# A change to a kernel

A Trainium2 kernel in raw Bass. Each change is traced through the code before it is run; then its result is given, and at the end why.

## The inputs

From the reference program:

~~~python
kernel_name = 'mk_adj_resnorm_d2_adj_r2_2e3fe5'
~~~

The reference program's inputs, by name, type and shape:

~~~text
x: float32 [5120, 64]
adj: float32 [5120, 5120]
L0_gnn_W_u: float32 [64, 64]
L0_gnn_diag_u: float32 [2048]
L0_gnn_par_u: float32 [2]
L0_gnn_W_i: float32 [64, 64]
L0_gnn_diag_i: float32 [3072]
L0_gnn_par_i: float32 [2]
L0_gnn_ln_gamma: float32 [64]
L0_gnn_ln_beta: float32 [64]
L1_gnn_weights: float32 [4, 64, 64]
L1_gnn_bias: float32 [64]
~~~

## The kernel

This version passes the check below. Parts that the changes do not touch are left out, as marked.

~~~python
import numpy as np
import concourse.bass as bass
import concourse.mybir as mybir
from concourse.alu_op_type import AluOpType as ALU
F32 = mybir.dt.float32
ACT = mybir.ActivationFunctionType
N, D = 5120, 64
USERS = 2048
P = 128
BLK = 512
# ... lines 11 to 17 stand in the diff
LO, HI = slice(0, D), slice(D, 2 * D)
def unit_of(s, i):
    return NB * s + (i if s % 2 == 0 else NB - 1 - i)
def row_of(u):
    return u // NB, (u % NB if (u // NB) % 2 == 0 else NB - 1 - u % NB)
UNITS = 4 * NB
def row_blocks(s, i):
    if s == 0 and i < PLAIN:
        return ([("single", j, LO, -1) for j in range(i, PLAIN)]
                + [("pair", j, None, unit_of(0, j)) for j in range(i)])
    if s == 0:
        return ([("pair", j, None, unit_of(0, j)) for j in range(PLAIN)]
                + [("single", j, HI, unit_of(0, j)) for j in range(PLAIN, i)])
    if s == 1:
        return ([("single", i, HI, unit_of(0, i))]
                + [("pair", j, None, unit_of(1, j)) for j in range(NB - 1, i, -1)])
# ... lines 34 to 40 stand in the diff
    return j == NB - 1
def dve_sums(u):
    return row_of(u) != (3, 0)
def act_sums(u):
    s, i = row_of(u)
    return {0: i >= PLAIN, 1: i < PLAIN + 1, 2: True, 3: True}[s]
def act_saves(u):
    return row_of(u)[0] < 3 and has("pair", u)
def dve_saves(u):
    s, i = row_of(u)
    return s == 0 and i > PLAIN
# ... lines 52 to 63 stand in the diff
    def link(self, ins):
        self.n += 1
        ins.then_inc(self.sem, 1)
        self.eng.wait_ge(self.sem, self.base + self.n)
def projections_in(u):
    if u == 2 * NB:
        return [u - 2, u - 1]
    if u == UNITS:
        return [u - 2, u - 1]
    return [u - 2] if NB <= u - 2 < 2 * NB - 2 or 3 * NB <= u - 2 else []
def build(nc, a_nat, a_tr, x, xT, w_u, w_i, diag, par_u, par_i, gamma, beta, bias, weights, out):
    from contextlib import ExitStack
    ctx = ExitStack()
    with ctx:
        def sb(name, shape):
            return ctx.enter_context(nc.sbuf_tensor(name, shape, F32))
        def sem(name):
            return ctx.enter_context(nc.semaphore(name))
        ring = sb("ring", [P, RING, SUB, BLK])
        kept = sb("kept", [P, NB, SUB, BLK])
        ops = sb("ops", [P, TILES, 2 * D])
        acc = sb("acc", [P, TILES, D])
        save = sb("save", [P, NB, BLK])
# ... lines 87 to 107 stand in the diff
        plain_used = sem("plain_used")
        fused_done = sem("fused_done")
        turned_a, turned_d = sem("turned_a"), sem("turned_d")
        kept_a, kept_d = sem("kept_a"), sem("kept_d")
        col_out = sem("col_out")
        col_turned = sem("col_turned")
        col_ready = sem("col_ready")
        h_done = sem("h_done")
        h_saved = sem("h_saved")
        blocks_used = sem("blocks_used")
        row_done = sem("row_done")
        sum_a, sum_d = sem("sum_a"), sem("sum_d")
        saved_a, saved_d = sem("saved_a"), sem("saved_d")
        row_turned = sem("row_turned")
        row_ready = sem("row_ready")
        pair_turned = sem("pair_turned")
        feat_ready = sem("feat_ready")
        proj_done = sem("proj_done")
        proj_used = sem("proj_used")
        var_ready, rstd_ready = sem("var_ready"), sem("rstd_ready")
        dve_step = sem("dve_step")
# ... lines 129 to 183 stand in the diff
                for a in range(SUB):
                    ins = nc.tensor.matmul(bank[into][LO if a % 2 == 0 else HI, :], lhs(a), rhs(a),
                                           start=first and a < 2, stop=last and a >= 2)
                return ins
            def transposes(into, src):
# ... lines 189 to 266 stand in the diff
                    pe.wait_ge(row_ready, u + 1)
# ... lines 268 to 279 stand in the diff
                if w:
                    pe.wait_ge(feat_ready, w)
                else:
                    pe.wait_ge(kept_a, EACH * ALL_H)
# ... lines 284 to 311 stand in the diff
                        pe.wait_ge(sum_d, upto(dve_sums, v))
                        pe.wait_ge(saved_a, upto(act_saves, v))
# ... lines 314 to 399 stand in the diff
                    act.wait_ge(pair_turned, w + 1)
                    if w:
                        act.wait_ge(proj_done, w)
# ... lines 403 to 425 stand in the diff
                    elif s == 2:
                        ins = copy(into[HI], single_bank[HI, :])
                    elif i:
                        ins = copy(into[LO], single_bank[LO, :])
                    else:
                        ins = copy(into, single_bank[:, :])
                    ins.then_inc(sum_a, 1)
                if act_saves(u):
                    act.wait_ge(sum_d, upto(dve_sums, u))
                    if upto(act_sums, u):
                        act.wait_ge(sum_a, upto(act_sums, u))
                    if dve_saves(u):
                        ins = copy(save[:, i, :], single_bank[:, :])
                    elif s == 1:
                        ins = copy(save[LO, i, :], pair_bank[LO, :])
# ... lines 441 to 448 stand in the diff
        @block.vector
        def _(dve):
            steps = Steps(dve, dve_step)
# ... lines 452 to 523 stand in the diff
                norms += 1
                for a in range(SUB):
                    ins = nc.vector.bn_stats(stats[:, a, :], src[:, a, :])
                link(ins)
                for a in range(SUB):
                    ins = nc.vector.bn_aggr(mv[:, a, :], stats[:, a, :])
                link(ins)
                nc.vector.tensor_scalar(veps[:, :], mv[:, :, 1], EPS, None, ALU.add).then_inc(var_ready, 1)
                dve.wait_ge(rstd_ready, norms)
                for a in range(SUB):
                    ins = nc.vector.tensor_scalar(to[:, a, :], src[:, a, :], mv[:, a, 0:1], rstd[:, a:a + 1],
                                                  ALU.subtract, ALU.mult)
                return ins
# ... lines 537 to 571 stand in the diff
                        found = (s == 1 and i > 0) or (s == 2 and i < NB - 1) or s == 3
                        first = single_bank[part, :]
                        if found:
                            dve.wait_ge(saved_a, upto(act_saves, unit_of(s - 1, i)))
                            if s == 1 and i > PLAIN:
                                dve.wait_ge(saved_d, upto(dve_saves, unit_of(s - 1, i)))
                    if found:
                        ins = add(into[part], first, save[part, i, :])
                    else:
                        ins = nc.vector.tensor_copy(into[part], first)
                    if has("pair", u) and not (s == 0 and i >= PLAIN):
                        link(ins)
                        ins = add(into[end], pair_bank[end, :], into[end])
                    ins.then_inc(sum_d, 1)
                if dve_saves(u):
# ... lines 587 to 611 stand in the diff
        def _(pool):
            nc.gpsimd.memset(minus_half[:, :], -0.5).then_inc(const_step, 1)
            nc.gpsimd.memset(ident[:, :], 0.0).then_inc(const_step, 1)
# ... lines 615 to 620 stand in the diff
def kernel(x, adj, L0_gnn_W_u, L0_gnn_diag_u, L0_gnn_par_u, L0_gnn_W_i, L0_gnn_diag_i, L0_gnn_par_i,
           L0_gnn_ln_gamma, L0_gnn_ln_beta, L1_gnn_weights, L1_gnn_bias):
    import concourse.bacc as bacc
    from concourse.bass_utils import run_bass_kernel_spmd
    nc = bacc.Bacc("TRN2", target_bir_lowering=False, num_devices=1, dynamic_dma_scratch_size=1024)
    lay = np.ascontiguousarray
    x, adj = np.asarray(x), np.asarray(adj)
    def blocks(m):
        return lay(m.reshape(NB, SUB, P, NB, BLK).transpose(3, 0, 2, 1, 4)).reshape(NB * NB, P, SUB * BLK)
    def by_partition(v):
# ... lines 631 to 637 stand in the diff
        "gamma": lay(L0_gnn_ln_gamma), "beta": lay(L0_gnn_ln_beta),
        "bias": lay(L1_gnn_bias), "weights": lay(L1_gnn_weights),
    }
    t = {name: nc.dram_tensor(name, a.shape, F32, kind="ExternalInput").ap() for name, a in arrays.items()}
    out = nc.dram_tensor("out", (P, TILES, D), F32, kind="ExternalOutput").ap()
# ... lines 643 to 646 left out
~~~

## The check

Each version is built for the chip and then run in the instruction-level simulator with its race detector on. The run must end, and the outputs must be finite and agree with the reference within bounds. A version can fail by a data race, a semaphore race, a deadlock, NaN or inf, wrong values, a read of memory that it has not written, or a refusal by the build. The simulator fills memory that was never written with NaN and refuses most reads of bytes that still belong to an earlier tile.

## Change 1, to the kernel above

~~~diff
--- before.py
+++ after.py
@@ -11,7 +11,7 @@
 SUB = BLK // P
 NB = N // BLK
 TILES = N // P
-FUSED = 4
+FUSED = 3
 PLAIN = NB - FUSED
 RING = NB
 EPS = 1e-5
@@ -34,7 +34,18 @@
     if s == 2:
         return ([("single", i, LO, unit_of(1, i))]
                 + [("pair", j, None, unit_of(2, j)) for j in range(i)])
-    return [("single", j, HI, unit_of(2, j)) for j in range(NB - 1, i - 1, -1)]
+    js = list(range(NB - 1, i - 1, -1))
+    if i == NB - 2:
+        js.reverse()
+    return [("single", j, HI, unit_of(2, j)) for j in js]
+AHEAD = {NB: (NB + 1, NB + 2), 2 * NB: (2 * NB + 1, 2 * NB + 2), 3 * NB: (3 * NB + 1,)}
+EARLY = {u for rows in AHEAD.values() for u in rows}
+def sweep_order():
+    for u in range(UNITS):
+        for v in AHEAD.get(u, ()):
+            yield v, 0
+        for m in range(u in EARLY, len(row_blocks(*row_of(u)))):
+            yield u, m
 def has(kind, u):
     return any(b[0] == kind for b in row_blocks(*row_of(u)))
 def stays(j):
@@ -52,12 +63,19 @@
 def upto(flag, u):
     return sum(flag(v) for v in range(u + 1))
 def projection(u):
-    s, i = row_of(u)
-    return {1: 0, 3: NB}[s] + u % NB
-TURN = 2 * NB
+    return u - NB
+def projections_in(u):
+    if u == 2 * NB:
+        return [u - 2, u - 1]
+    return [u - 2] if NB <= u - 2 < 2 * NB - 2 else []
+LANES = 3
+LAST = PLAIN - 1
+assert PLAIN == 2 * FUSED + 1
 COLS = NB
 ALL_H = FUSED * NB
+ALL_PLAIN = 2 * NB * FUSED
 EACH = SUB // 2
+ZEROED = 2
 class Steps:
     def __init__(self, eng, sem):
         self.eng, self.sem, self.base, self.n = eng, sem, 0, 0
@@ -87,21 +105,32 @@
         sums = sb("sums", [P, 2, BLK])
         tmp = sb("tmp", [P, SUB, D])
         work = sb("work", [P, SUB, D])
-        result = sb("result", [P, SUB, D])
         pfused = sb("pfused", [P, SUB, D])
+        result = pfused
         feat = sb("feat", [P, BLK])
         ident = sb("ident", [P, P])
-        w10_sb, w32_sb = sb("w10_sb", [P, D]), sb("w32_sb", [P, D])
-        wu_sb, wi_sb = sb("wu_sb", [D, D]), sb("wi_sb", [D, D])
+        w_pair = sb("w_pair", [P, 2 * D])
+        w_z = sb("w_z", [P, 2 * D])
+        w_w = sb("w_w", [P, 2 * D])
+        w_ui = sb("w_ui", [P, 2 * D])
         gamma_sb, beta_sb, bias_sb = sb("gamma_sb", [P, D]), sb("beta_sb", [P, D]), sb("bias_sb", [P, D])
         diag_sb, par_sb, coef = sb("diag_sb", [P, TILES]), sb("par_sb", [P, 4]), sb("coef", [P, 2])
         stats, mv = sb("stats", [P, SUB, 6]), sb("mv", [P, SUB, 2])
         veps, rstd, minus_half = sb("veps", [P, SUB]), sb("rstd", [P, SUB]), sb("minus_half", [P, SUB])
-        xT_sb = save[0:D].rearrange("p b c -> p (b c)")
+        xT_sb = save[:, 0:NB // 2, :].rearrange("p b c -> p (b c)")
+        w10_in, w32_in = tmp[:, 0, :], tmp[:, 1, :]
         bank = [ctx.enter_context(nc.psum_tensor(f"bank{n}", [P, BLK], F32)) for n in range(8)]
         PAIR_BANK, TURN_BANK, PROJ_BANK = 4, 6, 7
+        COL_BANK = 3
+        def single_bank_of(u):
+            return (u + 1) % 4
+        def column_sum(lane):
+            return feat[:, :] if lane == 2 else sums[:, lane, :]
         loaded = [sem(f"loaded{n}") for n in range(RING)]
+        xT_in, x_in = sem("xT_in"), sem("x_in")
+        w_in = sem("w_in")
         inputs_in = sem("inputs_in")
+        weights_ready = sem("weights_ready")
         const_step = sem("const_step")
         xw_done = sem("xw_done")
         e_ready = sem("e_ready")
@@ -129,55 +158,61 @@
         result_ready = sem("result_ready")
         stored = sem("stored")
         block = ctx.enter_context(nc.Block())
-        INPUTS = 15
+        INPUTS = 13
         NORMS = 3 * NB
-        def slot_of(b, fused):
-            return (2 * b + (not fused)) % RING
+        GROUPS = TILES // SUB // 2
+        def slot_of(b, lane):
+            return (LANES * b + lane) % RING
+        def loads_of(q, b, lane):
+            return LANES * NB // RING * q + (LANES * b + lane) // RING + 1
+        def plain_count(q, b, lane):
+            return 2 * NB * q + 2 * b + lane
         @block.sync
         def _(sp):
             def load(slot, src):
                 sp.dma_start(ring[:, slot], src).then_inc(loaded[slot], 16)
-            def wait_used(q, b, fused):
-                if fused:
+            def wait_used(q, m):
+                b, lane = m // LANES, m % LANES
+                if lane:
+                    sp.wait_ge(plain_used, plain_count(q, b, lane))
+                else:
                     sp.wait_ge(turned_d, EACH * (NB * q + b + 1))
-                else:
-                    sp.wait_ge(plain_used, NB * q + b + 1)
-            back = RING // 2
             def turn(q, first):
-                for b in range(NB):
-                    for fused in (True, False):
-                        if b >= back:
-                            wait_used(q, b - back, fused)
-                        elif not first:
-                            wait_used(q - 1, b + NB - back, fused)
-                        col = q + PLAIN if fused else q
-                        load(slot_of(b, fused), a_nat[bass.ds(col * NB + b, 1)].rearrange("o p c -> p (o c)")
-                             .rearrange("p (a c) -> p a c", a=SUB))
+                for m in range(LANES * NB):
+                    b, lane = m // LANES, m % LANES
+                    if m >= RING:
+                        wait_used(q, m - RING)
+                    elif not first:
+                        wait_used(q - 1, m + LANES * NB - RING)
+                    col = 2 * q + lane - 1 if lane else q + PLAIN
+                    load(slot_of(b, lane), a_nat[bass.ds(col * NB + b, 1)].rearrange("o p c -> p (o c)")
+                         .rearrange("p (a c) -> p a c", a=SUB))
+            sp.dma_start(xT_sb, xT).then_inc(xT_in, 16)
+            sp.dma_start(acc[:, :, :], x).then_inc(x_in, 16)
             turn(0, True)
             with sp.Fori(1, FUSED) as q:
                 turn(q, False)
-            for c in range(FUSED, PLAIN):
-                for b in range(NB):
-                    if c == FUSED:
-                        wait_used(FUSED - 1, NB - back + b // 2, b % 2 == 0)
-                    else:
-                        wait_used(c - 1, b, False)
-                    load(b, a_nat[c * NB + b].rearrange("p (a c) -> p a c", a=SUB))
+            for b in range(NB):
+                wait_used(FUSED - 1, LANES * NB - RING + b)
+                load(b, a_nat[LAST * NB + b].rearrange("p (a c) -> p a c", a=SUB))
             gone = []
-            for u in range(UNITS):
-                s, i = row_of(u)
-                row = row_blocks(s, i)
-                for m, (kind, j, half, need) in enumerate(row):
-                    if stays(j):
-                        continue
-                    n = len(gone)
-                    if n < RING:
-                        wait_used(PLAIN - 1, n, False)
-                    else:
-                        sp.wait_ge(*gone[n - RING])
-                    load(n % RING, a_tr[i * NB + j].rearrange("p (a c) -> p a c", a=SUB))
-                    done = sum(g[0] is blocks_used for g in gone)
-                    gone.append((row_done, u + 1) if m == len(row) - 1 else (blocks_used, done + 1))
+            counted = 0
+            for u, m in sweep_order():
+                i, row = row_of(u)[1], row_blocks(*row_of(u))
+                j = row[m][1]
+                if stays(j):
+                    continue
+                n = len(gone)
+                if n < RING:
+                    sp.wait_ge(plain_used, ALL_PLAIN + n + 1)
+                else:
+                    sp.wait_ge(*gone[n - RING])
+                load(n % RING, a_tr[i * NB + j].rearrange("p (a c) -> p a c", a=SUB))
+                if m == len(row) - 1:
+                    gone.append((row_done, u + 1))
+                else:
+                    counted += 1
+                    gone.append((blocks_used, counted))
         @block.tensor
         def _(pe):
             def single(into, lhs, rhs, first=True, last=True):
@@ -189,78 +224,72 @@
                 for a in range(SUB):
                     ins = nc.tensor.transpose(bank[into][:, a * P:(a + 1) * P], src(a), ident[:, :])
                 return ins
-            pe.wait_ge(inputs_in, 16 * INPUTS)
-            for g in range(TILES // 8):
-                w = wu_sb if g * 8 * P < USERS else wi_sb
-                for t in range(8):
-                    tile = g * 8 + t
-                    ins = nc.tensor.matmul(bank[g][:, t * D:(t + 1) * D],
-                                           xT_sb[:, tile * P:(tile + 1) * P], w[:, :], start=True, stop=True)
+            pe.wait_ge(xT_in, 16)
+            pe.wait_ge(w_in, 16 * 4)
+            for g in range(GROUPS):
+                if g >= 4:
+                    pe.wait_ge(e_ready, 2 * (g - 3))
+                for a in range(SUB):
+                    t = SUB * g + a
+                    for n, half in enumerate((LO, HI)):
+                        ins = nc.tensor.matmul(bank[2 * (g % 4) + n][:, a * P:(a + 1) * P],
+                                               xT_sb[half, t * P:(t + 1) * P], w_ui[half, :],
+                                               start=True, stop=True)
                 ins.then_inc(xw_done, 1)
-            pe.wait_ge(e_ready, TILES // 8)
+            pe.wait_ge(e_ready, 2 * GROUPS)
             pe.wait_ge(const_step, 3)
             def column_block(b, slot, at, into):
                 pe.wait_ge(loaded[slot], at)
                 return single(into, lambda a: ops[:, SUB * b + a, HI], lambda a: ring[:, slot, a, :],
                               b == 0, b == NB - 1)
-            def turn_column(k, which):
+            def turn_column(k, lane, first):
                 pe.wait_ge(col_out, k + 1)
-                transposes(2 + which, lambda a: sums[:, which, a * P:(a + 1) * P]).then_inc(col_turned, 1)
-            def add_h(q, b, first):
+                if not first:
+                    pe.wait_ge(col_ready, k)
+                transposes(COL_BANK, lambda a: column_sum(lane)[:, a * P:(a + 1) * P]).then_inc(col_turned, 1)
+            def add_h(q, b):
                 if b == 0:
-                    pe.wait_ge(col_ready, 2 * q + 1)
+                    pe.wait_ge(col_ready, LANES * q + 1)
                 pe.wait_ge(kept_a, EACH * (NB * q + b + 1))
                 pe.wait_ge(kept_d, EACH * (NB * q + b + 1))
-                if not (first and b < 2):
-                    pe.wait_ge(h_saved, NB * q + b - 1)
+                pe.wait_ge(h_saved, ZEROED + NB * q + b - 1)
                 single(PAIR_BANK + b % 2, lambda a: pfused[:, a, :],
                        lambda a: kept[:, b, a, :]).then_inc(h_done, 1)
             def turn_block(q, b, slices, first):
                 for k in slices:
                     if not (first and b == 0 and k < 2):
                         pe.wait_ge(kept_d if k % 2 else kept_a, EACH * (NB * q + b) + k // 2)
-                    transposes(TURN_BANK + k % 2, lambda a: ring[:, slot_of(b, True), a, k * P:(k + 1) * P]
+                    transposes(TURN_BANK + k % 2, lambda a: ring[:, slot_of(b, 0), a, k * P:(k + 1) * P]
                                ).then_inc(turned_d if k % 2 else turned_a, 1)
-            def turn(q, nth):
-                first = nth == 0
+            def turn(q, first):
                 for b in range(NB):
-                    at = 16 * (2 * q + 2 * b // RING + 1)
                     if b == 0 and not first:
-                        pe.wait_ge(col_out, 2 * q)
-                    ins = column_block(b, slot_of(b, True), at, 0)
-                    if b == NB - 1:
-                        ins.then_inc(fused_done, 1)
-                    if b and not first:
-                        add_h(q - 1, b - 1, nth == 1)
-                    if b:
-                        turn_block(q, b - 1, (0, 1), first)
-                    column_block(b, slot_of(b, False), at, 1).then_inc(plain_used, 1)
-                    if b == 0 and not first:
-                        turn_column(2 * q - 2, 0)
-                        turn_column(2 * q - 1, 1)
-                    if b:
-                        turn_block(q, b - 1, (2, 3), first)
+                        pe.wait_ge(col_out, LANES * q)
+                    for lane in range(LANES):
+                        ins = column_block(b, slot_of(b, lane), 16 * loads_of(q, b, lane), lane)
+                        if lane:
+                            ins.then_inc(plain_used, 1)
+                        elif b == NB - 1:
+                            ins.then_inc(fused_done, 1)
+                        if b == 0 and not first:
+                            turn_column(LANES * (q - 1) + lane, lane, lane == 0 and isinstance(q, int))
+                        if b and lane == 0 and not first:
+                            add_h(q - 1, b - 1)
+                        if b and lane < 2:
+                            turn_block(q, b - 1, (2 * lane, 2 * lane + 1), first)
                 if not first:
-                    add_h(q - 1, NB - 1, nth == 1)
+                    add_h(q - 1, NB - 1)
                 turn_block(q, NB - 1, range(SUB), first)
-            turn(0, 0)
-            turn(1, 1)
-            with pe.Fori(2, FUSED) as q:
-                turn(q, 2)
-            for c in range(FUSED, PLAIN):
-                k = FUSED + c
-                pe.wait_ge(col_out, k - 1)
-                for b in range(NB):
-                    at = 16 * (2 * FUSED + c - FUSED + 1)
-                    column_block(b, b, at, k % 2).then_inc(plain_used, 1)
-                    if b == 0 and c == FUSED:
-                        turn_column(k - 2, 0)
-                    if b == 0:
-                        turn_column(k - 1, (k - 1) % 2)
-                    if b and c == FUSED:
-                        add_h(FUSED - 1, b - 1, False)
-                if c == FUSED:
-                    add_h(FUSED - 1, NB - 1, False)
+            turn(0, True)
+            with pe.Fori(1, FUSED) as q:
+                turn(q, False)
+            for b in range(NB):
+                column_block(b, b, 16 * (LANES * FUSED + 1), 0).then_inc(plain_used, 1)
+                if b < LANES:
+                    turn_column(LANES * (FUSED - 1) + b, b, False)
+                if b:
+                    add_h(FUSED - 1, b - 1)
+            add_h(FUSED - 1, NB - 1)
             state = {"n": 0, "ready": 0}
             def need_row(u):
                 if u + 1 > state["ready"]:
@@ -268,12 +297,24 @@
                     state["ready"] = u + 1
             def turn_last(u):
                 if u == 0:
-                    return turn_column(COLS - 1, 1)
+                    return turn_column(COLS - 1, 0, False)
                 v = u - 1
+                into = single_bank_of(v)
                 pe.wait_ge(sum_d, upto(dve_sums, v))
-                pe.wait_ge(sum_a, upto(act_sums, v)) if upto(act_sums, v) else None
-                pe.wait_ge(saved_a, upto(act_saves, v)) if upto(act_saves, v) else None
-                transposes(v % 4, lambda a: sums[:, v % 2, a * P:(a + 1) * P]).then_inc(row_turned, 1)
+                if upto(act_sums, v):
+                    pe.wait_ge(sum_a, upto(act_sums, v))
+                if upto(act_saves, v):
+                    pe.wait_ge(saved_a, upto(act_saves, v))
+                if v < 2 * NB:
+                    ins = transposes(into, lambda a: sums[:, v % 2, a * P:(a + 1) * P])
+                else:
+                    if v == 2 * NB:
+                        pe.wait_ge(weights_ready, 3)
+                    for a in range(SUB):
+                        ins = nc.tensor.matmul(bank[into][:, a * P:(a + 1) * P],
+                                               sums[:, v % 2, a * P:(a + 1) * P],
+                                               (w_z if v < 3 * NB else w_w)[:, :], start=True, stop=True)
+                ins.then_inc(row_turned, 1)
             def project_turn(v):
                 w, i = projection(v), row_of(v)[1]
                 need_row(v)
@@ -284,28 +325,35 @@
                 transposes(TURN_BANK, lambda a: ops[:, SUB * i + a, :]).then_inc(pair_turned, 1)
             def project(v):
                 w = projection(v)
-                weights = w10_sb if w < NB else w32_sb
+                if w == 0:
+                    pe.wait_ge(weights_ready, 3)
                 pe.wait_ge(feat_ready, w + 1)
                 if w:
                     pe.wait_ge(proj_used, w)
                 else:
                     pe.wait_ge(kept_d, EACH * ALL_H)
                 for a in range(SUB):
-                    ins = nc.tensor.matmul(bank[PROJ_BANK][:, a * D:(a + 1) * D], feat[:, a * P:(a + 1) * P],
-                                           weights[:, :], start=True, stop=True)
+                    ins = nc.tensor.matmul(bank[PROJ_BANK][:, a * P:(a + 1) * P], feat[:, a * P:(a + 1) * P],
+                                           w_pair[:, :], start=True, stop=True)
                 ins.then_inc(proj_done, 1)
-            for u in range(UNITS):
+            begun, turned, emitted = set(), set(), {}
+            order = list(sweep_order())
+            for n, (u, m) in enumerate(order):
                 s, i = row_of(u)
                 row = row_blocks(s, i)
-                if u >= 4:
-                    need_row(u - 4)
-                elif u < 2:
-                    pe.wait_ge(col_out, COLS - 1 + u)
-                else:
-                    pe.wait_ge(col_ready, COLS - 3 + u)
+                kind, j, half, need = row[m]
+                ahead = u in EARLY and m == 0
                 singles = [m for m, b in enumerate(row) if b[0] == "single"]
                 pairs = [m for m, b in enumerate(row) if b[0] == "pair"]
-                if pairs:
+                if u not in begun:
+                    begun.add(u)
+                    if u >= 4:
+                        need_row(u - 4)
+                    elif u == 2:
+                        pe.wait_ge(col_ready, COLS)
+                    else:
+                        pe.wait_ge(col_out, COLS)
+                if pairs and m == pairs[0]:
                     before = [v for v in range(u) if v % 2 == u % 2 and has("pair", v)]
                     if before:
                         v = before[-1]
@@ -314,86 +362,88 @@
                         if upto(dve_saves, v):
                             pe.wait_ge(saved_d, upto(dve_saves, v))
                     else:
-                        pe.wait_ge(h_saved, ALL_H)
-                turned, project_at = False, None
-                for m, (kind, j, half, need) in enumerate(row):
-                    if not turned and (m == 1 or need == u - 1):
+                        pe.wait_ge(h_saved, ZEROED + ALL_H)
+                project_now = []
+                if not ahead:
+                    if u not in turned and (emitted.get(u) or need == u - 1):
+                        turned.add(u)
                         turn_last(u)
-                        turned = True
-                        todo = projections_in(u)
-                        for v in todo[:-1]:
+                        project_now = projections_in(u)
+                        for v in project_now[:-1]:
                             project_turn(v)
                             project(v)
-                        if todo:
-                            project_turn(todo[-1])
-                            project_at = m
-                    if need >= 0:
-                        need_row(need)
-                    if s == 0 and kind == "single" and half == LO:
-                        pe.wait_ge(col_ready, COLS if j == PLAIN - 1 else COLS - 1)
-                    if stays(j):
-                        block_of = lambda a: kept[:, i, a, :]
-                    else:
-                        slot, times = state["n"] % RING, state["n"] // RING
-                        pe.wait_ge(loaded[slot], 16 * (NB + times + 1))
-                        block_of = lambda a: ring[:, slot, a, :]
-                        state["n"] += 1
-                    if kind == "single":
-                        ins = single(u % 4, lambda a: ops[:, SUB * j + a, half], block_of,
-                                     m == singles[0], m == singles[-1])
-                    else:
-                        for a in range(SUB):
-                            ins = nc.tensor.matmul(bank[PAIR_BANK + u % 2][:, :], ops[:, SUB * j + a, :],
-                                                   block_of(a), start=m == pairs[0] and a == 0,
-                                                   stop=m == pairs[-1] and a == SUB - 1)
-                    if m == len(row) - 1:
-                        ins.then_inc(row_done, 1)
-                    elif not stays(j):
-                        ins.then_inc(blocks_used, 1)
-                    if project_at == m:
-                        project(projections_in(u)[-1])
-                        project_at = None
+                        if project_now:
+                            project_turn(project_now[-1])
+                    emitted[u] = emitted.get(u, 0) + 1
+                if need >= 0:
+                    need_row(need)
+                if s == 0 and kind == "single" and half == LO:
+                    pe.wait_ge(col_ready, COLS if j == LAST else COLS - 1)
+                if stays(j):
+                    block_of = lambda a: kept[:, i, a, :]
+                else:
+                    slot, times = state["n"] % RING, state["n"] // RING
+                    pe.wait_ge(loaded[slot], 16 * (NB + times + 1))
+                    block_of = lambda a: ring[:, slot, a, :]
+                    state["n"] += 1
+                if kind == "single":
+                    ins = single(single_bank_of(u), lambda a: ops[:, SUB * j + a, half], block_of,
+                                 m == singles[0], m == singles[-1])
+                else:
+                    for a in range(SUB):
+                        ins = nc.tensor.matmul(bank[PAIR_BANK + u % 2][:, :], ops[:, SUB * j + a, :],
+                                               block_of(a), start=m == pairs[0] and a == 0,
+                                               stop=m == pairs[-1] and a == SUB - 1)
+                if m == len(row) - 1:
+                    ins.then_inc(row_done, 1)
+                elif not stays(j):
+                    ins.then_inc(blocks_used, 1)
+                if project_now:
+                    project(project_now[-1])
+                if m == len(row) - 1 and u not in turned:
+                    turned.add(u)
+                    turn_last(u)
             turn_last(UNITS)
-            for v in projections_in(UNITS):
-                project_turn(v)
-                project(v)
         @block.scalar
         def _(act):
             def bc(v):
                 return v.partition_broadcast(P)
-            for to, src in ((xT_sb, xT), (wu_sb[:, :], w_u), (wi_sb[:, :], w_i), (acc[:, :, :], x),
-                            (diag_sb[:, 0:USERS // P], diag[0]), (diag_sb[:, USERS // P:], diag[1]),
+            for n, half in enumerate((LO, HI)):
+                act.dma_start(w_ui[half, LO], w_u).then_inc(w_in, 16)
+                act.dma_start(w_ui[half, HI], w_i).then_inc(w_in, 16)
+            for to, src in ((diag_sb[:, 0:USERS // P], diag[0]), (diag_sb[:, USERS // P:], diag[1]),
                             (par_sb[:, 0:2], bc(par_u)), (par_sb[:, 2:4], bc(par_i)),
                             (gamma_sb[:, :], bc(gamma)), (beta_sb[:, :], bc(beta)), (bias_sb[:, :], bc(bias)),
-                            (w10_sb[LO, :], weights[1]), (w10_sb[HI, :], weights[0]),
-                            (w32_sb[LO, :], weights[3]), (w32_sb[HI, :], weights[2])):
+                            (w10_in[LO], weights[1]), (w10_in[HI], weights[0]),
+                            (w32_in[LO], weights[3]), (w32_in[HI], weights[2])):
                 act.dma_start(to, src).then_inc(inputs_in, 16)
+            for to, w in ((w_z, 2), (w_w, 3)):
+                act.dma_start(to[:, HI], weights[w].unsqueeze(0).to_broadcast([2, D, D])).then_inc(inputs_in, 16)
             def copy(to, src):
                 return nc.scalar.activation(to, src, ACT.Copy)
-            def column_out(k, which, done, at):
+            def column_out(k, lane, done, at, first=False):
                 act.wait_ge(done, at)
-                if not (isinstance(k, int) and k < 2):
-                    act.wait_ge(col_turned, k - 1)
-                copy(sums[:, which, :], bank[which][:, :]).then_inc(col_out, 1)
+                if not first:
+                    act.wait_ge(col_turned, k - LANES + 1)
+                copy(column_sum(lane), bank[lane][:, :]).then_inc(col_out, 1)
             def keep(q, b, k):
                 act.wait_ge(turned_a, EACH * (NB * q + b) + k // 2 + 1)
                 copy(kept[:, b, k, :], bank[TURN_BANK][:, :]).then_inc(kept_a, 1)
-            def turn(q):
+            def turn(q, first):
                 for b in range(NB - 1):
                     if b == NB - 2:
-                        column_out(2 * q, 0, fused_done, q + 1)
+                        column_out(LANES * q, 0, fused_done, q + 1, first)
                     keep(q, b, 0)
                     if b == NB - 2:
-                        column_out(2 * q + 1, 1, plain_used, NB * (q + 1))
+                        column_out(LANES * q + 1, 1, plain_used, plain_count(q, NB - 1, 1), first)
                     keep(q, b, 2)
+                column_out(LANES * q + 2, 2, plain_used, plain_count(q, NB - 1, 2), first)
                 keep(q, NB - 1, 0)
                 keep(q, NB - 1, 2)
-            act.wait_ge(e_ready, TILES // 8)
-            turn(0)
+            turn(0, True)
             with act.Fori(1, FUSED) as q:
-                turn(q)
-            for c in range(FUSED, PLAIN):
-                column_out(FUSED + c, (FUSED + c) % 2, plain_used, NB * (c + 1))
+                turn(q, False)
+            column_out(COLS - 1, 0, plain_used, ALL_PLAIN + NB)
             def feats(u):
                 for v in projections_in(u):
                     w = projection(v)
@@ -403,23 +453,23 @@
                     copy(feat[:, :], bank[TURN_BANK][:, :]).then_inc(feat_ready, 1)
             def store(v):
                 i = row_of(v)[1]
-                act.wait_ge(result_ready, projection(v) - NB + 1)
+                act.wait_ge(result_ready, v - 3 * NB + 1)
                 act.dma_start(out[:, SUB * i:SUB * (i + 1), :], result[:, :, :]).then_inc(stored, 16)
             for u in range(UNITS):
                 s, i = row_of(u)
                 feats(u)
-                if u >= 3 * NB + 3:
-                    store(u - 3)
+                if u >= 3 * NB + 2:
+                    store(u - 2)
                 act.wait_ge(row_done, u + 1)
                 if u < 2:
-                    act.wait_ge(col_turned, COLS - 1 + u)
+                    act.wait_ge(col_turned, COLS)
                 else:
                     act.wait_ge(row_turned, u - 1)
-                single_bank, pair_bank = bank[u % 4], bank[PAIR_BANK + u % 2]
+                single_bank, pair_bank = bank[single_bank_of(u)], bank[PAIR_BANK + u % 2]
                 into = sums[:, u % 2, :]
                 if act_sums(u):
                     if s == 0:
-                        act.wait_ge(h_saved, ALL_H)
+                        act.wait_ge(h_saved, ZEROED + ALL_H)
                         ins = copy(into[HI], save[HI, i, :])
                     elif s == 1:
                         ins = copy(into[LO], single_bank[LO, :])
@@ -441,8 +491,6 @@
                     else:
                         ins = copy(save[HI, i, :], pair_bank[HI, :])
                     ins.then_inc(saved_a, 1)
-            store(UNITS - 3)
-            feats(UNITS)
             store(UNITS - 2)
             store(UNITS - 1)
             act.wait_ge(stored, 16 * NB)
@@ -452,72 +500,84 @@
             link = steps.link
             add = lambda to, a, b: nc.vector.tensor_tensor(to, a, b, ALU.add)
             mul = lambda to, a, b: nc.vector.tensor_tensor(to, a, b, ALU.mult)
+            def over_rows(v, n=SUB):
+                return v[:, :].unsqueeze(1).to_broadcast([P, n, D])
             dve.wait_ge(inputs_in, 16 * INPUTS)
             mul(coef[:, 0:1], par_sb[:, 0:1], par_sb[:, 1:2])
             link(mul(coef[:, 1:2], par_sb[:, 2:3], par_sb[:, 3:4]))
             for n, part in enumerate((diag_sb[:, 0:USERS // P], diag_sb[:, USERS // P:])):
                 ins = nc.vector.tensor_scalar(part, part, coef[:, n:n + 1], None, ALU.mult)
             link(ins)
-            for g in range(TILES // 8):
-                part = slice(8 * g, 8 * g + 8)
-                scaled = sums[:, g % 2, :].rearrange("p (t d) -> p t d", d=D)
+            dve.wait_ge(x_in, 16)
+            for g in range(GROUPS):
                 dve.wait_ge(xw_done, g + 1)
-                link(mul(scaled, bank[g][:, :].rearrange("p (t d) -> p t d", d=D),
-                         diag_sb[:, part].unsqueeze(2).to_broadcast([P, 8, D])))
-                add(ops[:, part, HI], scaled, acc[:, part, :]).then_inc(e_ready, 1)
+                for n in range(2):
+                    at = SUB * (g + GROUPS * n)
+                    part = slice(at, at + SUB)
+                    product = bank[2 * (g % 4) + n][:, :].rearrange("p (a f) -> p a f", f=2 * D)
+                    link(mul(work[:, :, :], product[:, :, LO if at * P < USERS else HI],
+                             diag_sb[:, part].unsqueeze(2).to_broadcast([P, SUB, D])))
+                    add(ops[:, part, HI], work[:, :, :], acc[:, part, :]).then_inc(e_ready, 1)
+                    dve.wait_ge(e_ready, 2 * g + n + 1)
+            nc.vector.scalar_tensor_tensor(acc[:, :, :], acc[:, :, :], 2.0, over_rows(beta_sb, TILES),
+                                           ALU.mult, ALU.add)
+            dve.wait_ge(const_step, 3)
+            for half in (LO, HI):
+                nc.vector.tensor_tensor(w_pair[:, half], w10_in, w32_in, ALU.subtract)
+            nc.vector.tensor_scalar(w_w[:, LO], w_w[:, HI], 2.0, None, ALU.mult)
+            link(nc.vector.tensor_scalar(w_z[:, HI], w_z[:, HI], 2.0, None, ALU.mult))
+            nc.vector.tensor_copy(w_w[:, HI], w_w[:, LO]).then_inc(weights_ready, 1)
+            add(w_z[:, LO], ident[:, LO], ident[:, HI]).then_inc(weights_ready, 1)
+            nc.vector.tensor_copy(veps[:, :], w_pair[:, 0:SUB]).then_inc(weights_ready, 1)
+            dve.wait_ge(weights_ready, 3)
             def halves(n):
                 v = bank[n][:, :].rearrange("p (a f) -> p a f", f=2 * D)
                 return v[:, :, LO], v[:, :, HI]
-            def fold_column(k, which, col, fused):
+            def fold_column(k, col, fused):
                 dve.wait_ge(col_turned, k + 1)
-                low, high = halves(2 + which)
+                low, high = halves(COL_BANK)
                 link(nc.vector.tensor_copy(tmp[:, :, :], high))
                 if fused:
                     add(pfused[:, :, :], low, tmp[:, :, :])
                 add(ops[:, bass.ds(SUB * col, SUB), LO], low, tmp[:, :, :]).then_inc(col_ready, 1)
                 dve.wait_ge(col_ready, k + 1)
-            def save_h(q, b, first):
+            def save_h(q, b):
                 dve.wait_ge(h_done, NB * q + b + 1)
-                share = bank[PAIR_BANK + b % 2][:, :]
-                if first:
-                    ins = nc.vector.tensor_copy(save[:, b, :], share)
-                else:
-                    dve.wait_ge(h_saved, NB * (q - 1) + b + 1)
-                    ins = add(save[:, b, :], share, save[:, b, :])
-                ins.then_inc(h_saved, 1)
+                dve.wait_ge(h_saved, ZEROED + NB * q + b)
+                add(save[:, b, :], bank[PAIR_BANK + b % 2][:, :], save[:, b, :]).then_inc(h_saved, 1)
             def keep(q, b, k):
                 dve.wait_ge(turned_d, EACH * (NB * q + b) + k // 2 + 1)
                 nc.vector.tensor_copy(kept[:, b, k, :], bank[TURN_BANK + 1][:, :]).then_inc(kept_d, 1)
-            def turn(q, nth):
+            def turn(q, first):
                 for b in range(NB):
-                    if b == 0 and nth:
-                        fold_column(2 * q - 2, 0, PLAIN + q - 1, True)
-                        fold_column(2 * q - 1, 1, q - 1, False)
+                    if b == 0 and not first:
+                        for lane in range(LANES):
+                            fold_column(LANES * (q - 1) + lane, 2 * (q - 1) + lane - 1 if lane else
+                                        PLAIN + q - 1, lane == 0)
                     if b:
-                        if nth:
-                            save_h(q - 1, b - 1, nth == 1)
+                        if not first:
+                            save_h(q - 1, b - 1)
                         keep(q, b - 1, 1)
                         keep(q, b - 1, 3)
-                if nth:
-                    save_h(q - 1, NB - 1, nth == 1)
+                if not first:
+                    save_h(q - 1, NB - 1)
                 keep(q, NB - 1, 1)
                 keep(q, NB - 1, 3)
-            turn(0, 0)
-            turn(1, 1)
-            done, per = steps.n, 2
-            with dve.Fori(2, FUSED) as q:
-                steps.base, steps.n = done + per * (q - 2), 0
-                turn(q, 2)
+            turn(0, True)
+            done, per = steps.n, LANES
+            with dve.Fori(1, FUSED) as q:
+                steps.base, steps.n = done + per * (q - 1), 0
+                turn(q, False)
                 assert steps.n == per
-            steps.base, steps.n = 0, done + per * (FUSED - 2)
-            fold_column(2 * FUSED - 2, 0, NB - 1, True)
-            fold_column(2 * FUSED - 1, 1, FUSED - 1, False)
+            steps.base, steps.n = 0, done + per * (FUSED - 1)
             for b in range(NB):
-                save_h(FUSED - 1, b, False)
-            for c in range(FUSED, PLAIN):
-                fold_column(FUSED + c, (FUSED + c) % 2, c, False)
-            def over_rows(v):
-                return v[:, :].unsqueeze(1).to_broadcast([P, SUB, D])
+                if b < LANES:
+                    q = FUSED - 1
+                    fold_column(LANES * q + b, 2 * q + b - 1 if b else PLAIN + q, b == 0)
+                if b:
+                    save_h(FUSED - 1, b - 1)
+            save_h(FUSED - 1, NB - 1)
+            fold_column(COLS - 1, LAST, False)
             norms = 0
             def norm(to, src):
                 nonlocal norms
@@ -537,35 +597,25 @@
             def use_projection(v):
                 w, i = projection(v), row_of(v)[1]
                 rows = slice(SUB * i, SUB * (i + 1))
-                product = bank[PROJ_BANK][:, 0:SUB * D].rearrange("p (a d) -> p a d", d=D)
                 dve.wait_ge(proj_done, w + 1)
-                if w < NB:
-                    link(add(acc[:, rows, :], product, over_rows(bias_sb)))
-                    add(acc[:, rows, :], acc[:, rows, :], ops[:, rows, HI]).then_inc(proj_used, 1)
-                    dve.wait_ge(proj_used, w + 1)
-                else:
-                    if w > NB:
-                        dve.wait_ge(result_ready, w - NB)
-                    add(work[:, :, :], product, acc[:, rows, :]).then_inc(proj_used, 1)
-                    dve.wait_ge(proj_used, w + 1)
-                    if w > NB:
-                        dve.wait_ge(stored, 16 * (w - NB))
-                    norm(result, work).then_inc(result_ready, 1)
+                link(add(acc[:, rows, :], halves(PROJ_BANK)[0], over_rows(bias_sb)))
+                add(acc[:, rows, :], acc[:, rows, :], ops[:, rows, HI]).then_inc(proj_used, 1)
+                dve.wait_ge(proj_used, w + 1)
             for u in range(UNITS):
                 s, i = row_of(u)
                 rows = slice(SUB * i, SUB * (i + 1))
                 dve.wait_ge(row_done, u + 1)
                 if u < 2:
-                    dve.wait_ge(col_turned, COLS - 1 + u)
+                    dve.wait_ge(col_turned, COLS)
                 else:
                     dve.wait_ge(row_turned, u - 1)
-                single_bank, pair_bank = bank[u % 4], bank[PAIR_BANK + u % 2]
+                single_bank, pair_bank = bank[single_bank_of(u)], bank[PAIR_BANK + u % 2]
                 into = sums[:, u % 2, :]
                 if dve_sums(u):
                     end = (LO, HI, LO, HI)[s]
                     part = slice(0, P) if s == 0 and i < PLAIN or s == 1 and i > PLAIN else end
                     if s == 0:
-                        dve.wait_ge(h_saved, ALL_H)
+                        dve.wait_ge(h_saved, ZEROED + ALL_H)
                         found = True
                         first = pair_bank[LO, :] if i >= PLAIN else single_bank[:, :]
                     else:
@@ -587,25 +637,31 @@
                     dve.wait_ge(saved_a, upto(act_saves, u))
                     add(save[HI, i, :], pair_bank[HI, :], save[HI, i, :]).then_inc(saved_d, 1)
                 dve.wait_ge(row_turned, u + 1)
-                low, high = halves(u % 4)
-                link(nc.vector.tensor_copy(tmp[:, :, :], high))
-                if s == 1:
+                low, high = halves(single_bank_of(u))
+                t0, sum_of = ops[:, rows, HI], acc[:, rows, :]
+                if s < 2:
+                    link(nc.vector.tensor_copy(tmp[:, :, :], high))
+                if s == 0:
+                    v = work[:, :, :]
+                    link(add(v, low, tmp[:, :, :]))
+                    link(norm(v, v))
+                    link(mul(v, v, over_rows(gamma_sb)))
+                    link(add(v, v, sum_of))
+                    norm(t0, v).then_inc(row_ready, 1)
+                elif s == 1:
                     add(ops[:, rows, LO], low, tmp[:, :, :]).then_inc(row_ready, 1)
-                else:
-                    link(add(work[:, :, :], low, tmp[:, :, :]))
-                if s == 0:
-                    w_ = work[:, :, :]
-                    link(norm(w_, w_))
-                    link(mul(w_, w_, over_rows(gamma_sb)))
-                    link(add(w_, w_, over_rows(beta_sb)))
-                    link(add(w_, w_, acc[:, rows, :]))
-                    link(add(w_, w_, acc[:, rows, :]))
-                    norm(ops[:, rows, HI], w_).then_inc(row_ready, 1)
-                elif s > 1:
-                    was = HI if s == 2 else LO
-                    nc.vector.scalar_tensor_tensor(ops[:, rows, was], work[:, :, :], 2.0, ops[:, rows, was],
-                                                   ALU.mult, ALU.subtract).then_inc(row_ready, 1)
+                elif s == 2:
+                    add(sum_of, high, sum_of)
+                    nc.vector.scalar_tensor_tensor(t0, low, 2.0, t0, ALU.mult, ALU.subtract
+                                                   ).then_inc(row_ready, 1)
+                else:
+                    add(work[:, :, :], high, sum_of).then_inc(row_ready, 1)
+                    if u > 3 * NB:
+                        dve.wait_ge(stored, 16 * (u - 3 * NB))
                 dve.wait_ge(row_ready, u + 1)
+                if s == 3:
+                    norm(result, work).then_inc(result_ready, 1)
+                    dve.wait_ge(result_ready, u - 3 * NB + 1)
                 for v in projections_in(u + 1):
                     use_projection(v)
         @block.gpsimd
@@ -615,6 +671,9 @@
             pool.wait_ge(const_step, 2)
             nc.gpsimd.affine_select(out=ident[:, :], in_=ident[:, :], compare_op=ALU.not_equal, fill=1.0,
                                     base=0, pattern=[[-1, P]], channel_multiplier=1).then_inc(const_step, 1)
+            pool.wait_ge(xw_done, GROUPS)
+            for part in (slice(0, NB // 2), slice(NB // 2, NB)):
+                nc.gpsimd.memset(save[:, part, :], 0.0).then_inc(h_saved, 1)
             with pool.Fori(0, NORMS) as n:
                 pool.wait_ge(var_ready, n + 1)
                 nc.gpsimd.tensor_tensor(rstd[:, :], veps[:, :], minus_half[:, :], ALU.pow).then_inc(rstd_ready, 1)
@@ -631,7 +690,7 @@
         return lay(v.reshape(-1, P).T)
     arrays = {
         "a_nat": blocks(adj), "a_tr": blocks(adj.T),
-        "x": lay(x.reshape(TILES, P, D).transpose(1, 0, 2)), "xT": lay(x.T),
+        "x": lay(x.reshape(TILES, P, D).transpose(1, 0, 2)), "xT": lay(x.reshape(2, N // 2, D).transpose(0, 2, 1)).reshape(P, N // 2),
         "w_u": lay(L0_gnn_W_u), "w_i": lay(L0_gnn_W_i),
         "diag_u": by_partition(np.asarray(L0_gnn_diag_u)), "diag_i": by_partition(np.asarray(L0_gnn_diag_i)),
         "par_u": lay(L0_gnn_par_u), "par_i": lay(L0_gnn_par_i),
~~~

### Trace

1. Inventory, in diff order.
 - Constants: `FUSED` 4→3, so `PLAIN` 7, `LAST` 6, `ALL_PLAIN` 60. Row 31 visits its blocks reversed. `sweep_order` hoists block 0 of rows 11, 12, 21, 22 and 31.
 - Buffers: `result` aliases `pfused`; new `w_pair`, `w_z`, `w_w`, `w_ui`. xT packs into `save[:,0:5]`, raw weights land in `tmp`, column lane 2 uses `feat`. Columns fold through bank 3; `single_bank_of(u)=(u+1)%4`.
 - SP: three loads per b, new counts, xT and x loads.
 - PE: packed xw product, three column lanes, new sweep, weight matmuls in place of late transposes.
 - ACT: DMAs, `column_out`, stores two rows late.
 - DVE: weight preparation, three folds, always-adding `save_h`, new row tails.
 - Pool: zeroes `save`, incrementing `h_saved` twice. Host: xT layout.

2. Space. Ring 81920, kept 81920, ops 20480, acc 10240, save 20480, sums 4096, tmp/work/pfused 3072, feat 2048, ident 512, four weight tensors 2048, gamma/beta/bias 768, small tensors 360: 227944 bytes. 224 KiB less the kernel's 1024-byte scratch is 228352. The removed `result` (1024) and four 256-byte weights equal the 2048 added, so growth is zero.

3. Inputs. `w_in` gets 4 DMAs, and PE waits 64. `inputs_in` gets 2+2+3+4+2=13, matching `INPUTS`. The two `to_broadcast([2, D, D])` sources have 8192 elements, as does `[128, 64]`. The shapes are written differently; whether the builder accepts that is not printed, and the Trainium skill does not say. It allows a source to repeat.

4. xw product. GROUPS=5; group g writes banks `2*(g%4)+n`. For g=4, banks 0 and 1 wait `e_ready` 2, both adds of g=0. Could the two 64-row tiles collide? The Trainium skill's PSUM page warns against different row tiles in one bank; here LO goes only to even banks and HI only to odd. Host `reshape(2, N//2, D).transpose(0,2,1)` puts tiles 0..19 in LO and 20..39 in HI, matching `at = SUB*(g+GROUPS*n)`. Then `save` is zeroed after `pool.wait_ge(xw_done, GROUPS)`.

5. Ring. Thirty loads per q over ten slots are three uses. `loads_of(q,b,lane)` is 3q+m//10+1; the last column expects 16*10, then the sweep expects 16*(10+times+1). Reuse of m waits for m-10: lane 0 through `turned_d` 2(10q+b+1), lanes 1 and 2 through `plain_used` 20q+2b+lane. PE increments in that order. The last column's slot b waits on m=20+b, whose slot is b.

6. Is bank 0 free for the last column? The old `pe.wait_ge(col_out, k - 1)` is gone. At q=2 ACT issues `column_out(6, 0, ...)` before `keep(2,8,0)`. PE's `turn_block(2,9,...)` waits `kept_a` 2*29=58, which only `keep(2,8,2)` supplies. The Trainium skill's TensorE page calls ACT strict FIFO, and increments fire on completion, so that copy of bank 0 has ended before `column_block(0,0,...)` is issued. Closed. Other passes keep `wait_ge(col_out, LANES*q)`.

7. Column buffers. `column_out(k)` waits `col_turned` k-2, so column k-3 has been transposed: k=3 waits 1, k=9 waits 7. Bank 3 is reused after `col_ready` k. At q=1, lane 0, that wait is 0 and passes. `feat` last holds column 8; ACT passes `col_turned` 10 before any sweep use.

8. Does the turn loop block? At b=9 PE signals `fused_done`, does `add_h(q-1,8)`, then turns slices 0 and 1 of block 8; ACT takes lane 0, then keep(8,0). PE next issues lane 1 and slices 2 and 3, the latter waiting only for keep(8,0). Lane 2 follows before block 9's turns, so ACT's last column wait is met. DVE's three folds at b=0 match three `turn_column` calls. In the tail, column 8's turn needs `col_ready` 8, given by b=1's fold before save_h(2,0) blocks.

9. `h_saved`. Pool gives 1 and 2; DVE adds only after `wait_ge(h_saved, ZEROED + NB*q + b)`, at least 2. Thus PE's first wait for 1 is met only by Pool. At b=2 PE waits 3, the save of b=0 with the same pair bank. `add_h(q-1,b-1)` precedes `turn_block(q,b-1)`, so `kept` is read before overwriting. DVE rewrites `pfused` after `save_h(...,9)`, hence after its last reader.

10. Early sweep rows. After row 9 come 11.0 and 12.0. They need rows 7 and 8; row 8 was turned at row 9's second block. Row 12 uses bank 1, last row 8's, covered by `need_row(8)`. Row 10 has need 9=u-1 and turns row 9. Row 11.1 needs 10 and turns 10; row 12.1 needs 10, then 12.2 turns 11.
 Rows 21.0 and 22.0 need T1 of units 18 and 17; row 18 turns within row 19. Row 20 turns 19 and does projections 18 and 19; row 21.1 turns 20, row 22.2 turns 21. Row 31.0 reads j=8, unit 28, already turned in row 29. Row 30 turns 29; row 31.1 has no turn, so the end-of-row branch turns 30. No cycle.

11. SP and PE both walk `sweep_order`, skip `stays(j)` and count non-final blocks. Row 31's j=8 becomes a `blocks_used` entry and its final j=9 stays resident, so PE signals `row_done`. Both counts agree.

12. Start banks: row 0 bank 1, row 1 bank 2, row 2 bank 3, row 3 bank 0. Rows 0, 1 and 3 wait `col_out` 10; row 2 waits `col_ready` 10, the last fold of bank 3. ACT and DVE wait `col_turned` 10 before rewriting `sums`.

13. Algebra. T2=2LT1-T0 and T3=2LT2-T1 give T0(W0-W2)+T1(W1-W3)+2LT1·W2+2LT2·W3. `w_pair` supplies the first two, with T1 in LO. `w_z` is `[I;I]` beside doubled W2, so low is the folded sum and high the product. `w_w` has doubled W3 in both halves. Its HI overwrite follows the link behind its LO writer. `acc` becomes 2x+beta after the last E was formed; `use_projection` later overwrites it with product plus bias, then adds T0.
 `weights_ready` 3 is waited before the first projection and before v=20. `tmp` is first overwritten after that same DVE wait.

14. Result alias. At u, DVE adds into `work`, increments `row_ready`, then waits `stored` 16(u-30) before norming into `pfused`. For u=31, ACT must store row 30 at iteration 32; finishing iteration 31 needs no result of row 31. For u=39, ACT leaves its loop and runs `store(38)`. The next write of `work` follows `result_ready`. Norms total 20+10=30=`NORMS`, and each fold has one link, so `steps.n == per` holds at 3.

15. Weighing. No fault is found. The riskiest access is the last column's first write into bank 0 without its own `col_out` wait; the `kept_a` 58 wait closes it through ACT's order. Residual doubt is the broadcast DMA's shape. The forecast is a pass.

Verdict before the run: it passes the check (chance of passing: 80 in 100).

### Result

The version deadlocked.

~~~text
DeadlockException: Deadlock detected!
simulate(): machine quiescent with 30 timeline(s) still parked — deadlock:
  Core 0: PE waits for ACT, ACT waits for PE.
  The program has branches, so an instruction said to be still to come may never run.
  Core 0: PE is stuck at I-3397 (Matmult, kernel.py:225): feat_ready (Sem138) is 10 and must be >= 20. ACT I-4209 (Activation, kernel.py:423) would add 1, but comes 
~~~

## Trying a fix

PE is stuck in a transpose: `feat_ready` is 10 and must be 20. ACT I-4209 would add 1; the message is cut after "but comes". The change adds a `projections_in` without late projections above `class Steps`, but the old definition, below that class and outside the diff, rebinds the name. It still returns `[u - 2]` for u=32, so `project_turn(30)` runs. The changed `projection`, `u - NB`, makes w 20, and `pe.wait_ge(feat_ready, w)` asks for 20. Rows 10 to 19 supplied only ten feats. ACT's next feat, in `feats(32)`, waits for `pair_turned` 21, which PE has yet to give. PE, ACT and DVE must all see the new list. Deleting the old definition does that once; renumbering `projection` would revive projections whose result path was removed.

~~~diff
--- before.py
+++ after.py
@@ -84,10 +84,4 @@
         ins.then_inc(self.sem, 1)
         self.eng.wait_ge(self.sem, self.base + self.n)
-def projections_in(u):
-    if u == 2 * NB:
-        return [u - 2, u - 1]
-    if u == UNITS:
-        return [u - 2, u - 1]
-    return [u - 2] if NB <= u - 2 < 2 * NB - 2 or 3 * NB <= u - 2 else []
 def build(nc, a_nat, a_tr, x, xT, w_u, w_i, diag, par_u, par_i, gamma, beta, bias, weights, out):
     from contextlib import ExitStack
~~~

With one definition left, the projections are those of units 10 to 19, w 0 to 9, on PE, ACT and DVE alike, and nothing asks for `feat_ready` 20. For u=32 PE goes on with row 32 while ACT stores row 30. No buffer or count is added. The remaining risk is in the tail of row 31 and in rows 32 to 39, which the deadlock hid: the `stored` waits, the `result` alias and the values. Their counts trace through, so a pass is likely. Chance of passing: 88 in 100.

The patched version passed the check.

The run confirms that the sweep now ends and the outputs agree; the patched version was not run on a chip. The patch cures the fault: the new definition is now the one that PE, ACT and DVE use. It adds no wait and takes back nothing that the change set out to do. Editing the old definition in place and dropping the new one would also do, since both stand above `build`.

## Why change 1 failed

The rule is from the code: in Python the later `def` of a name replaces the earlier one when the calls are made after both. Before the change there was one definition, and `projection` numbered the units of the last row set from `NB` on, straight after the first ten, so its waits could be met. A chip would hang too (not run): the hang page of the Trainium skill lists unsatisfiable semaphore waits as a cause.

The trace in hindsight. Step 1 left the new `projections_in` out of the inventory, and no later step asked which definition is in force. Step 10 ended the sweep with "No cycle" after following block order and turns, and covered projections only up to row 20. Step 14 traced the last rows through `store` and `norm` without calling `projections_in(u)` for u=32 to 39, and step 15's "No fault is found" rested on both. Step 8 also has slices 2 and 3 wait only for `keep(8,0)`; slice 3 waits on `kept_d` for DVE's keep of slice 1, a slip that did not bear on this deadlock.

The printed kernel shows the old `def projections_in(u):` directly after `class Steps`, and no hunk removes it. Evaluating that later body at u=32, and the new `projection` on its result, would have shown the mismatch before the run. The doubt in step 3 about the broadcast DMA's shape did not matter: the patched version, with those DMAs unchanged, was built and passed.

To carry over. When a change adds a function whose name already exists in unchanged code, find which definition is the last one executed before the calls. Evaluate that one for all the trips, the last ones included, against the semaphore counts built on its result.
